# A change to a kernel

A Trainium2 kernel in raw Bass. Each change is traced through the code before it is run; then its result is given, and at the end why.

## The inputs

From the reference program:

~~~python
kernel_name = 'mk_vit_tower_d1_tok_img256_r4_701a72'
~~~

The reference program's inputs, by name, type and shape:

~~~text
x: float32 [2, 1, 1024, 64]
L0_tok_d_gamma_batched: float32 [1024, 1024]
L0_tok_Wq: float32 [64, 64]
L0_tok_bq: float32 [64]
L0_tok_Wk: float32 [64, 64]
L0_tok_bk: float32 [64]
L0_tok_Wv: float32 [64, 64]
L0_tok_bv: float32 [64]
L0_tok_Wo: float32 [64, 64]
L0_tok_bo: float32 [64]
L0_tok_prelu_a: float32 []
L0_attn_E: float32 [64, 256]
L0_attn_Dx: float32 [256, 64]
L0_attn_Dy: float32 [256, 64]
L0_ffn_gate_w: float32 [64, 8]
L0_ffn_gate_b: float32 [8]
L0_ffn_w1: float32 [8, 64, 256]
L0_ffn_b1: float32 [8, 256]
L0_ffn_w2: float32 [8, 256, 64]
L0_ffn_b2: float32 [8, 64]
~~~

## The kernel

This version passes the check below. Parts that the changes do not touch are left out, as marked.

~~~python
import concourse.bass as bass
from concourse import mybir
from contextlib import ExitStack
B, T, D = 2, 1024, 64
N = 256
NE, F = 8, 256
P = 128
NT = T // P
HALF = T // 2
CAP = (5 * B * T) // (4 * NE)
SLOTS = NE * CAP
KS = CAP // 64
PAIRS = NE // 2
DECAY = 0.97
TILE_DECAY = DECAY ** P
WARM = 6
WARM_SCATTER = 50
LN_EPS, L1_EPS = 1e-5, 1e-12
BIG = 1e35
PROJ = [("wq", 2 * D), ("wk", 2 * D), ("wv", D), ("bq", 1), ("bk", 1), ("bv", D)]
PARAMS = [("wo", 2 * D), ("bo", D), ("dxt", N), ("dyt", N), ("et", 2 * D), ("a", 1), ("b1", 2 * NE), ("b2", PAIRS * D), ("gate", 2 * NE), ("gb", NE)]
CONSTS = [("ident", P), ("ident97", P), ("upper", P), ("tri", P), ("near", P), ("prev", P),
          ("grow", 1), ("decay", 1), ("first", NT * NE), ("base", NT * NE), ("halves", 2)]
def place(tau):
    return 2 * (tau % 4) + tau // 4
GROUPS = [(0, 0, 8), (1, 0, 4), (1, 4, 2), (1, 6, 2)]
RECURRENCE = ([("wo", 0, 9), ("prelu", 0, 20), ("centre", 0, 20), ("norm", 0, 30), ("norm", 1, 5), ("vt", 0, 16), ("vt", 1, 6)]
              + [("dx", n, 7) for n in range(4)]
              + [("usum", 0, 10), ("usum", 1, 10), ("clamp", 0, 22), ("beta", 0, 32), ("scan", 0, 13), ("at", 0, 26), ("scan", 1, 13),
                 ("at", 1, 24), ("wt", 0, 7), ("wt", 1, 7)]
              + [("chunk", j, 12) for j in range(NT)] + [("aT", 0, 20)] + [("dy", n, 9) for n in range(4)]
              + [("q", 0, 45), ("q", 1, 20), ("h2", 0, 22), ("h3", 0, 40), ("gate", 0, 30), ("slots", 0, 15)])
EXPERTS = ([("xt", 0, 130), ("up", 0, 25), ("xt", 1, 10), ("up", 1, 25)]
           + sum([[("down", p, 20), ("xt", p + 2, 10), ("up", p + 2, 25)] for p in range(PAIRS - 2)], [])
           + [("down", PAIRS - 2, 20), ("down", PAIRS - 1, 20), ("gather", 0, 0)])
MIXING_START = 10
MIXING_FILL = 14
def mixing_units(b):
    return ([("proj", b, i) for i in range(4)] + [("score", b, 0), ("score", b, 1), ("proj", b, 4)]
            + [("score", b, i) for i in range(2, 2 * NT)])
UNITS = {(b, name, i): n + b * (2 * NT + 5) for b in range(B) for n, (name, _, i) in enumerate(mixing_units(b))}
UNIT_LIST = sum([mixing_units(b) for b in range(B)], [])
def program_order():
    mixing = [[("x", b, 0), ("x", b, 1)] + mixing_units(b) + [("retained", b, 0)] for b in range(B)]
    at, timed = 0, []
    for name, i, share in RECURRENCE + EXPERTS:
        timed.append((at, (name, 0, i)))
        at += share
    at = MIXING_START
    for stage in mixing[1]:
        timed.append((at, stage))
        at += MIXING_FILL
    for name, i, share in RECURRENCE + EXPERTS:
        timed.append((at, (name, 1, i)))
        at += share
        if name == "slots":
            timed.append((at, ("prob", 0, 0)))
            timed.append((at, ("finish", 0, 0)))
    for n in range(1, len(GROUPS)):
        timed.append((at, ("finish", 1, n)))
    return mixing[0] + [stage for _, stage in sorted(timed, key=lambda entry: entry[0])]
ORDER = program_order()
def columns(table):
    at, out = 0, {}
    for name, width in table:
        out[name] = (at, at + width)
        at += width
    return out, at
ACOL, AWIDTH = columns(PROJ)
PCOL, PWIDTH = columns(PARAMS)
CCOL, CWIDTH = columns(CONSTS)
def build(nc, x2, wa, gammaT, params, consts, w1, w2, out, slots_in, slots_out):
    f32, f32r, bf16, i32 = mybir.dt.float32, mybir.dt.float32r, mybir.dt.bfloat16, mybir.dt.int32
    ALU = mybir.AluOpType
    ACT = mybir.ActivationFunctionType
    AX = mybir.AxisListType.X
    ctx = ExitStack()
    with ctx:
        def sb(name, shape, dt=f32):
            return ctx.enter_context(nc.sbuf_tensor(name, shape, dt))
        def pb(name, shape, dt=f32):
            return ctx.enter_context(nc.psum_tensor(name, shape, dt))
        def sem(name):
            return ctx.enter_context(nc.semaphore(name))
        def ts(j):
            return slice(j * P, (j + 1) * P)
        def hs(i):
            return slice(i * HALF, (i + 1) * HALF)
        def both(name, shape, dt=f32):
            return [sb(f"{name}_{b}", shape, dt) for b in range(B)]
        def small(name):
            return [sb(name, [P, NT, D]), small_room(name).rearrange("p (j d) -> p j d", d=D)]
        def flat(name):
            return [sb(name, [P, HALF]), small_room(name)]
        def small_room(name):
            k = small_used[0]
            small_used[0] += 1
            if k < NG:
                return gs[:, k, :]
            if k < NG + 4:
                return x_sb[(k - NG) // 2][:, hs(k % 2)]
            return sb(name + "_1", [P, HALF])[:, :]
        def in_gamma(name, shape, lo, pattern, **sizes):
            chunks = shape[1] * shape[2] // T
            view = gam[:, lo:lo + chunks, :] if pattern is None else gam[:, lo:lo + chunks, :].rearrange("p a t -> p (a t)").rearrange(pattern, **sizes)
            return [sb(name, shape), view]
# ... lines 107 to 113 left out
        par = sb("par", [P, PWIDTH])
        cst = sb("cst", [P, CWIDTH])
        warm = sb("warm", [P, HALF], bf16)
        w1_hilo = sb("w1_hilo", [P, NE, F], f32r)
# ... lines 118 to 129 left out
        hm = hm_all[:, :].rearrange("p (a g c t) -> p a g c t", a=2, g=2, c=2)
# ... lines 131 to 135 left out
        NG = 6
# ... lines 137 to 149 left out
        flat_ = "p a t -> p (a t)"
# ... lines 151 to 156 left out
        h3 = both("h3", [P, NT, D])
# ... lines 158 to 163 left out
        NC = 40
        col_sb = both("col_sb", [P, NC, NT])
        ring2 = pb("S01", [P, T])
        S2 = pb("S2", [P, HALF])
        S = [ring2[:, 0:HALF], ring2[:, HALF:T], S2[:, :]]
        R = pb("R", [P, HALF])
        M0 = [pb("M0", [P, HALF]), S2]
        M3 = [pb("M3", [P, HALF]), R]
        AB = [pb("AB", [P, T]), ring2]
        ABh = [[AB[b][:, 0:HALF], AB[b][:, HALF:T]] for b in range(B)]
        def pcol(name, lo=0, hi=P):
            a, z = PCOL[name]
            return par[lo:hi, a:z]
        def ccol(name):
            a, z = CCOL[name]
            return cst[:, a:z]
        DXB = [[M0[b][:, :], M3[b][:, :], ABh[b][0], ABh[b][1]] for b in range(B)]
        DYB = [[ABh[b][0], ABh[b][1], M0[b][:, :], ABh[b][0]] for b in range(B)]
        XTB = AB[0][:, 0:KS * P]
        UPB = [[M0[0]], [S2, ring2[:, 0:HALF], ring2[:, HALF:T], M0[0]]]
        DNB = [[M3[0][:, 0:CAP]], [R[:, 0:CAP], M3[0][:, 0:CAP]]]
        def over(col, n):
            return col.unsqueeze(2).to_broadcast([P, NT, n])
        d_x = [sem(f"d_x{b}") for b in range(B)]
        d_wa, d_par, d_cst, d_w1, d_w2 = (sem(n) for n in ("d_wa", "d_par", "d_cst", "d_w1", "d_w2"))
        d_gam = [sem(f"d_gam{i}") for i in range(NT)]
        d_zero, d_out = sem("d_zero"), sem("d_out")
        d_scatter = [sem(f"d_scatter{b}") for b in range(B)]
        d_xb = [[sem(f"d_xb{b}{p}") for p in range(PAIRS)] for b in range(B)]
        d_yb = [sem(f"d_yb{b}") for b in range(B)]
        d_gather = [sem(f"d_gather{g}") for g in range(len(GROUPS))]
        s_set = sem("s_set")
        s_bfc = sem("s_bfc")
        s_etc = sem("s_etc")
        s_whi, s_wlo = sem("s_whi"), sem("s_wlo")
# ... lines 199 to 220 left out
        s_h3t, s_h3tev = sem("s_h3t"), sem("s_h3tev")
        s_lg, s_lgev, s_dl, s_ex = sem("s_lg"), sem("s_lgev"), sem("s_dl"), sem("s_ex")
        s_oh, s_cum, s_cumev, s_slot = sem("s_oh"), sem("s_cum"), sem("s_cumev"), sem("s_slot")
        s_xt, s_xthi, s_xtlo = sem("s_xt"), sem("s_xthi"), sem("s_xtlo")
        s_up, s_hma, s_hmd = sem("s_up"), sem("s_hma"), sem("s_hmd")
# ... lines 226 to 229 left out
        SET_WARM, SET_ZERO, SET_BIG = 1, 3, 5
        block = ctx.enter_context(nc.Block())
        @block.sync
        def _(sp):
# ... lines 234 to 237 left out
            sp.dma_start(x_sb[1][:, :], x2[1]).then_inc(d_x[1], 16)
            sp.dma_start(par[:, :], params).then_inc(d_par, 16)
            sp.dma_start(cst[:, :], consts).then_inc(d_cst, 16)
            for g in range(2):
# ... lines 242 to 244 left out
            for b in range(B):
                rows = slots_in[b].rearrange("(p r) d -> p (r d)", p=P)
                for k in range(4):
                    sp.dma_start(rows[:, k * CAP:(k + 1) * CAP], yg[b][:, 0:KS, :].rearrange("p j d -> p (j d)")).then_inc(d_zero, 16)
            for b in range(B):
                sp.wait_ge(d_scatter[b], 16 * NT)
# ... lines 251 to 253 left out
                for p in range(PAIRS):
                    for g in range(2):
                        for twice in range(2):
                            sp.dma_start(xb[p][64 * g:64 * g + 64, :, twice, :], src[g, p]).then_inc(d_xb[b][p], 16)
                dst = slots_out[b].rearrange("(g e p k) d -> g e p (k d)", g=2, e=PAIRS, p=64)
                for p in range(PAIRS):
# ... lines 260 to 262 left out
            for n, (b, first, tiles) in enumerate(GROUPS):
                sp.wait_ge(s_fin, n + 1)
                for f in range(2):
                    lo, hi = f * HALF + first // 2 * P, f * HALF + (first + tiles) // 2 * P
                    sp.dma_start(out[b, lo:hi, :].rearrange("(j p) d -> p j d", p=P),
                                 fin[b][:, first + f:first + tiles:2, :]).then_inc(d_out, 16)
            sp.wait_ge(d_out, 16 * 2 * len(GROUPS))
        @block.gpsimd
        def _(pool):
            nc.gpsimd.memset(warm[:, :], 0.0).then_inc(s_set, 1)
            for b in range(B):
                nc.gpsimd.memset(yg[b][:, :, :], 0.0).then_inc(s_set, 1)
            nc.gpsimd.memset(ones[:, :], 1.0).then_inc(s_set, 1)
            nc.gpsimd.memset(big[:, :], BIG).then_inc(s_set, 1)
            def scaled_l(b, i):
                c = col_sb[b]
                pool.wait_ge(s_cl, b + 1)
                nc.gpsimd.tensor_tensor(lbc[b][:, :, :], hc[b][:, :, :], over(c[:, 21, :], D), ALU.mult).then_inc(s_lb, 1)
                nc.gpsimd.tensor_tensor(lb[b][:, :, :], hc[b][:, :, :], over(c[:, 20, :], D), ALU.mult).then_inc(s_lb, 1)
            def scatter(b, i):
                if b == 0:
                    pool.wait_ge(d_zero, 16 * 4 * B)
                pool.wait_ge(s_slot, b + 1)
                pool.wait_ge(s_h3, b + 1)
                for j in range(NT):
                    nc.gpsimd.indirect_dma_start(
                        slots_in[b], bass.IndirectOffsetOnAxis(ap=slot_i[b][:, j:j + 1], axis=0),
                        h3[b][:, j, :], None, bounds_check=SLOTS - 1, oob_is_err=False).then_inc(d_scatter[b], 16)
            def gather(b, i):
                pool.wait_ge(s_set, SET_ZERO)
                pool.wait_ge(d_zero, 16 * 4 * B)
                pool.wait_ge(d_yb[b], 16 * 2 * PAIRS)
                for n, (gb, first, tiles) in enumerate(GROUPS):
                    if gb != b:
                        continue
                    for j in range(first, first + tiles):
                        nc.gpsimd.indirect_dma_start(
                            yg[b][:, j, :], None, slots_out[b],
                            bass.IndirectOffsetOnAxis(ap=slot_i[b][:, j:j + 1], axis=0),
                            bounds_check=SLOTS - 1, oob_is_err=False).then_inc(d_gather[n], 16)
            def second_copy(b, i):
                if i == 0:
                    pool.wait_ge(s_r, b + 1)
                    nc.gpsimd.tensor_tensor(vn[b][:, :, 1, :], hc[b][:, :, :], over(col_sb[b][:, 4, :], D), ALU.mult).then_inc(s_vn2, 1)
# ... lines 307 to 311 left out
        def _(act):
            fn = nc.scalar.activation
            def split(b, i):
                if b == 0 and i == 0:
                    act.wait_ge(d_wa, 16)
                    fn(wa_hilo[:, :], wa_sb[:, 0:5 * D], ACT.Copy).then_inc(s_whi, 1)
                act.wait_ge(d_x[b], 16)
                if b > 0:
                    act.wait_ge(s_proj, 5 * b)
                fn(x_hi[:, hs(i)], x_sb[b][:, hs(i)], ACT.Copy).then_inc(s_xhi, 1)
            def proj(b, i):
                if i == 4:
                    return
                act.wait_ge(s_proj, 5 * b + i + 1)
                dst, bias = (q_hi, ACOL["bq"][0]) if i % 2 == 0 else (k_hilo, ACOL["bk"][0])
                fn(dst[:, hs(i // 2)], S[UNITS[b, "proj", i] % 3], ACT.Identity, bias=wa_sb[:, bias:bias + 1]).then_inc(s_hi, 1)
            def retained(b, i):
                act.wait_ge(s_gv, NT * (b + 1))
                fn(ret[b][:, :], R[:, :], ACT.Copy).then_inc(s_ret, 1)
                if b == 0:
                    act.wait_ge(d_par, 16)
                    fn(dx_hilo[:, :], pcol("dxt"), ACT.Copy).then_inc(s_whi, 1)
                else:
                    act.wait_ge(d_w1, 32)
                    fn(w1_hilo[:, :, :], w1_raw, ACT.Copy).then_inc(s_whi, 1)
            def half_root(b, k):
                c = col_sb[b]
                act.wait_ge(s_var[k], b + 1)
                fn(c[:, 30 + k, :], c[:, 25 + k, :], ACT.Sqrt, scale=0.25).then_inc(s_root[k], 1)
            def centre(b, i):
                act.wait_ge(s_hc, b + 1)
                fn(sq[b][:, :, :], hc[b][:, :, :], ACT.Square).then_inc(s_hsq, 1)
            def norm(b, k):
                half_root(b, k)
            def vt(b, i):
                act.wait_ge(s_vt, 2 * b + i + 1)
                fn(vh[b][:, hs(i)], ABh[b][i], ACT.Copy).then_inc(s_vhi, 1)
            def dx(b, n):
                act.wait_ge(s_dx, 4 * b + n + 1)
                fn(w[b][:, n % 2, hs(n // 2)], DXB[b][n], ACT.Relu).then_inc(s_u, 1)
            def turned(b, g):
                act.wait_ge(s_wt, 4 * b + g + 1)
                tiles = 2 if g < 3 else 1
                fn(wT[b][:, 2 * g:2 * g + tiles, :].rearrange("p j n -> p (j n)"),
                   ABh[b][g % 2][:, 0:tiles * 2 * P], ACT.Copy).then_inc(s_wtev, 1)
            def chunk(b, j):
                if j in (1, 3):
                    turned(b, j // 2 + 2)
            def aT_(b, i):
                act.wait_ge(s_a, b + 1)
                fn(aT2[b][:, :], M0[b][:, :], ACT.Square).then_inc(s_aev, 1)
                fn(aT[b][:, :], M0[b][:, :], ACT.Copy).then_inc(s_aev, 1)
                half_root(b, 2)
            def q(b, i):
                if i == 0:
                    act.wait_ge(s_q, b + 1)
                    fn(sq[b][:, :, :].rearrange("p j d -> p (j d)"), M3[b][:, :], ACT.Square).then_inc(s_qsq, 1)
                else:
                    half_root(b, 3)
            def h2(b, i):
                act.wait_ge(s_h2, b + 1)
                fn(sq[b][:, :, :], h2c[b][:, :, :], ACT.Square).then_inc(s_h2sq, 1)
            def h3_(b, i):
                half_root(b, 4)
                act.wait_ge(s_h3t, b + 1)
                fn(h3T[b][:, :], ABh[b][0], ACT.Copy).then_inc(s_h3tev, 1)
            act.wait_ge(s_set, SET_WARM)
            fn(junk[:, :], warm[:, 0:1], ACT.Sqrt)
            def slots_split(b, p):
                n = PAIRS * b + p
                act.wait_ge(s_xt, n + 1)
                if n >= 2:
                    act.wait_ge(s_up, 4 * n - 4)
                fn(xbT_hi[:, n % 2, :, :, :].rearrange("d k g s -> d (k g s)"), XTB, ACT.Copy).then_inc(s_xthi, 1)
            def up(b, p):
                n = PAIRS * b + p
                for g in range(2):
                    act.wait_ge(s_up, 4 * n + 2 * g + 1)
                    if n >= 2:
                        act.wait_ge(s_dn, n - 1)
                    a = PCOL["b1"][0] + 2 * (p + PAIRS * g)
                    banks = UPB[b]
                    fn(hm[:, n % 2, g, 0, :], banks[2 * g % len(banks)][:, 0:CAP], ACT.Relu, bias=par[:, a:a + 1]).then_inc(s_hma, 1)
            def slots(b, i):
                if b == B - 1:
                    for a in range(B):
                        act.wait_ge(s_dl, a + 1)
                        fn(ex[a][:, :, :], lg[a][:, :, :], ACT.Exp).then_inc(s_ex, 1)
            mine = {"x": split, "proj": proj, "retained": retained, "centre": centre, "norm": norm, "vt": vt, "dx": dx, "wt": turned,
                    "chunk": chunk, "aT": aT_, "q": q, "h2": h2, "h3": h3_, "slots": slots, "xt": slots_split, "up": up}
            for stage, b, i in ORDER:
                if stage in mine:
                    mine[stage](b, i)
        @block.vector
        def _(dve):
            count = [0]
            def link(ins):
                count[0] += 1
                ins.then_inc(s_chain, 1)
                dve.wait_ge(s_chain, count[0])
            tt, tsc, stt = nc.vector.tensor_tensor, nc.vector.tensor_scalar, nc.vector.scalar_tensor_tensor
            reduce = nc.vector.tensor_reduce
            def inverse_root(b, k, dst, signal=None):
                c = col_sb[b]
                v, half, r0, t = c[:, 25 + k, :], c[:, 30 + k, :], c[:, 35, :], c[:, 36, :]
                dve.wait_ge(s_root[k], b + 1)
                link(nc.vector.reciprocal(r0, half))
                link(tt(t, r0, v, ALU.mult))
                link(stt(t, t, 0.25, half, ALU.mult, ALU.add))
                if signal is None:
                    link(nc.vector.reciprocal(dst, t))
                else:
                    nc.vector.reciprocal(dst, t).then_inc(signal, 1)
                    dve.wait_ge(signal, b + 1)
            def low(dst, src, hi, half=slice(0, P)):
                return tt(dst[half, :], src[half, :], hi[half, :].bitcast(f32), ALU.subtract)
            upper = slice(D, P)
            def split(b, i):
                if b == 0 and i == 0:
                    dve.wait_ge(s_whi, 1)
                    low(wa_hilo[:, :], wa_sb[:, 0:5 * D], wa_hilo[:, :], upper).then_inc(s_wlo, 1)
                dve.wait_ge(s_xhi, 2 * b + i + 1)
                low(x_lo[:, hs(i)], x_sb[b][:, hs(i)], x_hi[:, hs(i)]).then_inc(s_xlo, 1)
# ... lines 435 to 449 left out
            def score(b, i):
                s, f = divmod(i, 2)
                n = 2 * NT * b + i
                dve.wait_ge(d_gam[s], 16)
                dve.wait_ge(s_score, n + 1)
                if n >= NG:
                    dve.wait_ge(s_gv, (n - NG) // 2 + 1)
                tt(gs[:, n % NG, :], S[UNITS[b, "score", i] % 3], gam[:, s, hs(f)], ALU.mult).then_inc(s_gs, 1)
            def retained(b, i):
                if b > 0:
                    dve.wait_ge(s_whi, 3)
                    low(w1_hilo[:, :, :], w1_raw, w1_hilo[:, :, :], upper).then_inc(s_wlo, 1)
                    return
                dve.wait_ge(s_whi, 2)
# ... lines 464 to 472 left out
            def prelu(b, i):
                dve.wait_ge(s_mix, b + 1)
                bo = pcol("bo").unsqueeze(1).to_broadcast([P, NT, D])
                tt(y1[b][:, :, :], M0[b][:, :].rearrange("p (j d) -> p j d", d=D), bo, ALU.add).then_inc(s_y, 1)
                dve.wait_ge(s_y, b + 1)
                link(tsc(y2[b][:, :, :], y1[b][:, :, :], 0.0, pcol("a"), ALU.min, ALU.mult))
                link(stt(h[b][:, :, :], y1[b][:, :, :], 0.0, y2[b][:, :, :], ALU.max, ALU.add))
            def centre(b, i):
                c = col_sb[b]
                link(reduce(c[:, 0, :], h[b][:, :, :], AX, ALU.add))
                link(tsc(c[:, 1, :], c[:, 0, :], 1.0 / D, None, ALU.mult))
                tt(hc[b][:, :, :], h[b][:, :, :], over(c[:, 1, :], D), ALU.subtract).then_inc(s_hc, 1)
            def norm(b, k):
                c = col_sb[b]
                if k == 0:
                    dve.wait_ge(s_hsq, b + 1)
                    link(reduce(c[:, 2, :], sq[b][:, :, :], AX, ALU.add))
                    tsc(c[:, 25, :], c[:, 2, :], 1.0 / D, LN_EPS, ALU.mult, ALU.add).then_inc(s_var[0], 1)
                    tsc(c[:, 3, :], c[:, 2, :], 1.0 / D, None, ALU.mult)
                    dve.wait_ge(s_var[0], b + 1)
                    inverse_root(b, 0, c[:, 4, :], s_r)
                    tt(vn[b][:, :, 0, :], hc[b][:, :, :], over(c[:, 4, :], D), ALU.mult).then_inc(s_vn, 1)
                else:
                    link(tt(c[:, 5, :], c[:, 4, :], c[:, 4, :], ALU.mult))
                    link(tt(c[:, 5, :], c[:, 5, :], c[:, 3, :], ALU.mult))
                    tsc(c[:, 26, :], c[:, 5, :], LN_EPS, None, ALU.add).then_inc(s_var[1], 1)
                    dve.wait_ge(s_var[1], b + 1)
            def vt(b, i):
                dve.wait_ge(s_vhi, 2 * b + i + 1)
                low(vl[b][:, hs(i)], ABh[b][i], vh[b][:, hs(i)]).then_inc(s_vlo, 1)
            def dx(b, n):
                if n % 2 == 0:
                    return
                f = n // 2
                dve.wait_ge(s_u, 4 * b + n + 1)
                tt(yT[b][:, 0, hs(f)], w[b][:, 0, hs(f)], w[b][:, 1, hs(f)], ALU.add).then_inc(s_us, 1)
            def usum(b, i):
                if i == 0:
                    return
                c = col_sb[b]
                inverse_root(b, 1, c[:, 6, :])
                link(tt(c[:, 7, :], c[:, 4, :], c[:, 6, :], ALU.mult))
                dve.wait_ge(s_usum, b + 1)
                cm = c[:, 8, :].rearrange("p (f j) -> p j f", f=2)
                link(tsc(cm, M3[b][:, 0:NT].rearrange("p (j f) -> p j f", f=2), 1.0 / L1_EPS, 1.0, ALU.mult, ALU.min))
                nc.vector.tensor_tensor_scan(c[:, 9, :], ones8[:, :], c[:, 8, :], 0.0, ALU.mult, ALU.add).then_inc(s_cm, 1)
            def clamp(b, i):
                c = col_sb[b]
                U = M3[b][:, 0:NT]
                M = M3[b][:, NT:2 * NT].rearrange("p (f j) -> p j f", f=2)
# ... lines 523 to 528 left out
                link(stt(c[:, 20, :], c[:, 7, :], ccol("grow"), c[:, 11, :], ALU.mult, ALU.mult))
                tsc(c[:, 21, :], c[:, 20, :], TILE_DECAY, None, ALU.mult).then_inc(s_cl, 1)
                link(tsc(c[:, 12, :], c[:, 11, :], ccol("decay"), None, ALU.mult))
            def scan(b, i):
                dve.wait_ge(s_abc, b + 1)
                lo, hi = (1, HALF) if i == 0 else (HALF, T)
                for n in range(2):
                    nc.vector.tensor_tensor_scan(w[b][:, n, lo:hi], AB[b][:, lo - 1:hi - 1], w[b][:, n, lo:hi],
                                                 w[b][:, n, lo - 1:lo], ALU.mult, ALU.add).then_inc(s_w, 1)
            def at(b, i):
                mask = ccol("upper").unsqueeze(1).to_broadcast([P, 4, P])
                dve.wait_ge(s_at, 2 * b + i + 1)
                src = (M0 if i == 0 else M3)[b][:, :].rearrange("p (j t) -> p j t", t=P)
                tt(att[b][:, 4 * i:4 * i + 4, :], src, mask, ALU.mult).then_inc(s_att, 1)
            def chunk(b, j):
                if j == NT - 1:
                    return
                dve.wait_ge(s_c, (NT - 1) * b + j + 1)
                if j == 0:
                    nc.vector.tensor_copy(state[b][:, 1, :], M3[b][:, 0:2 * D]).then_inc(s_st, 1)
                else:
                    dve.wait_ge(s_st, (NT - 1) * b + j)
                    stt(state[b][:, j + 1, :], state[b][:, j, :], TILE_DECAY, M3[b][:, 0:2 * D],
                        ALU.mult, ALU.add).then_inc(s_st, 1)
            def aT_(b, i):
                c = col_sb[b]
                link(tt(c[:, 13, :], c[:, 12, :], c[:, 12, :], ALU.mult))
                dve.wait_ge(s_sa, b + 1)
                tt(c[:, 14, :], c[:, 13, :], M3[b][:, 0:NT], ALU.mult).then_inc(s_saev, 1)
                dve.wait_ge(s_saev, b + 1)
                tsc(c[:, 27, :], c[:, 14, :], 1.0 / D, LN_EPS, ALU.mult, ALU.add).then_inc(s_var[2], 1)
            def dy(b, n):
                dve.wait_ge(s_dy, 4 * b + n + 1)
                stt(yT[b][:, n % 2, hs(n // 2)], DYB[b][n], 0.0, w[b][:, n % 2, hs(n // 2)], ALU.max, ALU.mult).then_inc(s_yy, 1)
            def q(b, i):
                c = col_sb[b]
                if i == 0:
# ... lines 566 to 571 left out
                    link(tt(c[:, 18, :], c[:, 18, :], c[:, 17, :], ALU.mult))
                    tsc(c[:, 28, :], c[:, 18, :], 1.0 / D, LN_EPS, ALU.mult, ALU.add).then_inc(s_var[3], 1)
                    dve.wait_ge(s_var[3], b + 1)
                else:
                    inverse_root(b, 3, c[:, 19, :])
                    link(tt(c[:, 19, :], c[:, 19, :], c[:, 16, :], ALU.mult))
                    tt(pq[b][:, :, :], M3[b][:, :].rearrange("p (j d) -> p j d", d=D), over(c[:, 19, :], D), ALU.mult).then_inc(s_p, 1)
            def h2(b, i):
                c = col_sb[b]
                dve.wait_ge(s_p, b + 1)
                tt(h2c[b][:, :, :], hc[b][:, :, :], pq[b][:, :, :], ALU.add).then_inc(s_h2, 1)
                dve.wait_ge(s_h2sq, b + 1)
                link(reduce(c[:, 22, :], sq[b][:, :, :], AX, ALU.add))
                tsc(c[:, 29, :], c[:, 22, :], 1.0 / D, LN_EPS, ALU.mult, ALU.add).then_inc(s_var[4], 1)
                dve.wait_ge(s_var[4], b + 1)
            def h3_(b, i):
                c = col_sb[b]
                inverse_root(b, 4, c[:, 23, :])
                tt(h3[b][:, :, :], h2c[b][:, :, :], over(c[:, 23, :], D), ALU.mult).then_inc(s_h3, 1)
            def gates(b, i):
                c = col_sb[b]
                dve.wait_ge(s_lg, b + 1)
# ... lines 594 to 606 left out
                link(reduce(c[:, 38, :], key[b][:, :, :], AX, ALU.add))
            def slots(b, i):
                c = col_sb[b]
                dve.wait_ge(s_cum, b + 1)
                v4 = "p (j f) e -> p j f e"
                tt(key[b][:, :, :].rearrange(v4, f=2), M0[b][:, 0:NT * NE].rearrange("p (f j e) -> p j f e", f=2, e=NE),
                   oh[b][:, :, :].rearrange(v4, f=2), ALU.mult).then_inc(s_cumev, 1)
                dve.wait_ge(s_cumev, b + 1)
                link(reduce(c[:, 39, :], key[b][:, :, :], AX, ALU.add))
                link(stt(c[:, 38, :], c[:, 39, :], -1.0, c[:, 38, :], ALU.add, ALU.add))
                link(tsc(c[:, 39, :], c[:, 39, :], float(CAP), float(2 * SLOTS), ALU.is_gt, ALU.mult))
                tt(slot_i[b][:, :], c[:, 38, :], c[:, 39, :], ALU.add).then_inc(s_slot, 1)
            def probabilities(b, i):
                for b in range(B):
                    c = col_sb[b]
                    dve.wait_ge(s_ex, b + 1)
                    link(reduce(c[:, 0, :], ex[b][:, :, :], AX, ALU.add))
                    link(nc.vector.reciprocal(c[:, 2, :], c[:, 0, :]))
                    link(tt(fin[b][:, :, :], h2c[b][:, :, :], over(c[:, 1, :], D), ALU.add))
            def slots_split(b, p):
                n = PAIRS * b + p
                dve.wait_ge(s_xthi, n + 1)
                flat_ = "d k g s -> d (k g s)"
                low(xbT_lo[:, n % 2, :, :, :].rearrange(flat_), XTB, xbT_hi[:, n % 2, :, :, :].rearrange(flat_)).then_inc(s_xtlo, 1)
            def up(b, p):
                n = PAIRS * b + p
                for g in range(2):
                    dve.wait_ge(s_up, 4 * n + 2 * g + 2)
                    if n >= 2:
                        dve.wait_ge(s_dn, n - 1)
                    a = PCOL["b1"][0] + 2 * (p + PAIRS * g) + 1
                    banks = UPB[b]
                    tsc(hm[:, n % 2, g, 1, :], banks[(2 * g + 1) % len(banks)][:, 0:CAP], par[:, a:a + 1], 0.0,
                        ALU.add, ALU.max).then_inc(s_hmd, 1)
            def down(b, p):
                dve.wait_ge(s_dn, PAIRS * b + p + 1)
                if b > 0:
                    dve.wait_ge(d_yb[b - 1], 16 * 2 * PAIRS)
                a = PCOL["b2"][0] + p * D
                b2 = par[:, a:a + D].unsqueeze(1).to_broadcast([P, KS, D])
                src = DNB[b][p % len(DNB[b])].rearrange("p (k d) -> p k d", d=D)
                tt(yb_sb[:, p, :, :], src, b2, ALU.add).then_inc(s_yb, 1)
            def finish(_, n):
                b, first, tiles = GROUPS[n]
                c = col_sb[b]
                t4 = slice(first, first + tiles)
                y, pos, mask, rep = yg[b][:, t4, :], fpos[:, 0:tiles, :], fmask[:, 0:tiles, :], frep[:, 0:tiles, :]
                z = fin[b][:, t4, :]
                dve.wait_ge(d_gather[n], 16 * tiles)
# ... lines 656 to 671 left out
        def _(pe):
            mm = nc.tensor.matmul
            def bank_free(n):
                if n < 3:
                    return
                name, b, i = UNIT_LIST[n - 3]
                if name == "score":
                    pe.wait_ge(s_gs, 2 * NT * b + i + 1)
                elif i == 4:
                    pe.wait_ge(s_v, b + 1)
                else:
                    pe.wait_ge(s_lo, 4 * b + i + 1)
            def twice(dst, hilo, hi, lo):
                mm(dst, hilo, hi, start=True, stop=False)
                return mm(dst, hilo, lo, start=False, stop=True)
# ... lines 687 to 701 left out
            def retained_part(b, s):
                if s == 0:
                    pe.wait_ge(s_v, b + 1)
                if s == 0 and b > 0:
                    pe.wait_ge(s_ret, b)
                pe.wait_ge(s_gs, 16 * b + 2 * s + 2)
                for f in range(2):
                    last = mm(R[D * f:D * f + D, :], v_sb[:, s, :], gs[:, (16 * b + 2 * s + f) % NG, :],
                              start=(s == 0), stop=(s == NT - 1))
                last.then_inc(s_gv, 1)
            def score(b, i):
                s, f = divmod(i, 2)
                if i in (0, 1, NT):
                    pe.wait_ge(s_lo, 4 * b + {0: 2, 1: 3, NT: 4}[i])
                n = UNITS[b, "score", i]
                bank_free(n)
                twice(S[n % 3], k_hilo[:, ts(s)], q_hi[:, hs(f)], q_lo[:, hs(f)]).then_inc(s_score, 1)
                if f == 1 and s >= 1:
                    retained_part(b, s - 1)
            def retained(b, i):
                retained_part(b, NT - 1)
            def wo(b, i):
                pe.wait_ge(s_ret, b + 1)
                if b == 0:
                    pe.wait_ge(d_par, 16)
                    pe.wait_ge(d_cst, 16)
                    pe.wait_ge(s_set, SET_BIG)
                for j in range(4):
                    last = mm(M0[b][:, ts(j)], ret[b][:, ts(j)], pcol("wo"), start=True, stop=True)
                last.then_inc(s_mix, 1)
            def vt(b, i):
                pe.wait_ge(s_vn, b + 1)
                pe.wait_ge(s_vn2, b + 1)
                for tau in range(4 * i, 4 * i + 4):
                    tile = vn[b][:, place(tau), :, :].rearrange("p g d -> p (g d)")
                    last = nc.tensor.transpose(ABh[b][i][:, ts(tau % 4)], tile, ccol("ident"))
                last.then_inc(s_vt, 1)
            def dx(b, n):
                f, c = divmod(n, 2)
                if n == 0:
                    pe.wait_ge(s_wlo, 2)
                    pe.wait_ge(s_y, b + 1)
                if c == 0:
                    pe.wait_ge(s_vlo, 2 * b + f + 1)
                twice(DXB[b][n], dx_hilo[:, ts(c)], vh[b][:, hs(f)], vl[b][:, hs(f)]).then_inc(s_dx, 1)
            def usum(b, i):
                pe.wait_ge(s_us, 2 * b + i + 1)
                pe.wait_ge(s_u, 4 * b + 2)
                for tau in range(4 * i, 4 * i + 4):
                    last = mm(M3[b][:, place(tau):place(tau) + 1], yT[b][:, 0, ts(tau)], ones[:, :], start=True, stop=True)
                if i == 1:
                    last.then_inc(s_usum, 1)
            def clamp(b, i):
                pe.wait_ge(s_cm, b + 1)
                cm, run = col_sb[b][:, 8, :], col_sb[b][:, 9, :]
                mm(M3[b][:, NT:2 * NT], ccol("near"), cm, start=True, stop=False)
                mm(M3[b][:, NT + 1:2 * NT], ccol("prev"), cm[:, 0:NT - 1], start=False, stop=False)
                mm(M3[b][:, NT + 2:2 * NT], big[:, :], run[:, 0:NT - 2], start=False, stop=True).then_inc(s_m, 1)
            def beta(b, i):
                pe.wait_ge(s_beta, b + 1)
                pe.wait_ge(s_u, 4 * b + 4)
                for tau in range(NT):
                    k = place(tau)
                    last = mm(ABh[b][tau // 4][:, ts(tau % 4)], col_sb[b][:, 11, k:k + 1].to_broadcast([P, P]), ccol("ident97"),
                              start=True, stop=True)
                last.then_inc(s_abc, 1)
            def at(b, i):
                pe.wait_ge(s_w, 4 * b + 2 * i + 2)
                if i == 0:
                    pe.wait_ge(s_u, 4 * b + 1)
                if i == 1:
                    pe.wait_ge(s_beta, b + 1)
                for tau in range(4 * i, 4 * i + 4):
                    for c in range(2):
                        last = mm((M0 if i == 0 else M3)[b][:, ts(tau % 4)], w[b][:, c, ts(tau)], w[b][:, c, ts(tau)],
                                  start=(c == 0), stop=(c == 1))
                last.then_inc(s_at, 1)
            def turned(b, g):
                if g >= 2:
                    pe.wait_ge(s_wtev, 4 * b + g - 1)
                else:
                    pe.wait_ge(s_w, 4 * b + 4)
                for j in range(2 * g, min(2 * g + 2, NT - 1)):
                    for c in range(2):
                        at_ = (j % 2) * 2 * P + c * P
                        last = nc.tensor.transpose(ABh[b][g % 2][:, at_:at_ + P], w[b][:, c, ts(j)], ccol("ident"))
                last.then_inc(s_wt, 1)
# ... lines 789 to 811 left out
            def aT_(b, i):
                pe.wait_ge(s_aev, 2 * b + 1)
                pe.wait_ge(s_st, (NT - 1) * (b + 1))
                for j in range(4):
                    last = mm(M3[b][:, 2 * j:2 * j + 2], aT2[b][:, ts(j)], ccol("halves"), start=True, stop=True)
                last.then_inc(s_sa, 1)
            def dy(b, n):
                f, c = divmod(n, 2)
                if n == 0:
                    pe.wait_ge(s_aev, 2 * b + 2)
                    pe.wait_ge(s_wtev, 4 * b + 4)
                if n == 3:
                    pe.wait_ge(s_yy, 4 * b + 1)
                a = PCOL["dyt"][0] + c * P
                mm(DYB[b][n], par[D * f:D * f + D, a:a + P], aT[b][D * f:D * f + D, :], start=True, stop=True).then_inc(s_dy, 1)
            def q(b, i):
                if i == 1:
                    return
                pe.wait_ge(s_etc, 1)
                pe.wait_ge(s_saev, b + 1)
                pe.wait_ge(s_yy, 4 * b + 4)
                for tau in range(NT):
                    for c in range(2):
                        k = place(tau)
                        last = mm(M3[b][:, k * D:(k + 1) * D], yT[b][:, c, ts(tau)], etc[:, c, :], start=(c == 0), stop=(c == 1))
                last.then_inc(s_q, 1)
            def h3_(b, i):
                pe.wait_ge(s_h3, b + 1)
                for j in range(4):
                    last = nc.tensor.transpose(ABh[b][0][:, ts(j)], h3[b][:, 2 * j:2 * j + 2, :].rearrange("p f d -> p (f d)"), ccol("ident"))
                last.then_inc(s_h3t, 1)
            def gates(b, i):
                pe.wait_ge(s_h3tev, b + 1)
                pe.wait_ge(s_p, b + 1)
                pe.wait_ge(s_qsq, b + 1)
                for j in range(4):
                    last = mm(M3[b][:, 2 * j * NE:(2 * j + 2) * NE], h3T[b][:, ts(j)], pcol("gate"), start=True, stop=True)
                last.then_inc(s_lg, 1)
            def slots(b, i):
                pe.wait_ge(s_bfc, 2)
                pe.wait_ge(s_oh, b + 1)
                terms = [(M0[b][:, 0:NT * NE].rearrange("p (f j e) -> p f j e", f=2, e=NE), tri_bf,
                          oh[b][:, :, :].rearrange("p (j f) e -> p f j e", f=2))]
                for tau in range(NT - 1):
                    k, n = place(tau), NT - 1 - tau
                    terms.append((M0[b][:, (tau + 1) * NE:NT * NE].rearrange("p (j e) -> p j e", e=NE), ones_bf,
                                  oh[b][:, k:k + 1, :].to_broadcast([P, n, NE])))
                for a in range(b):
                    for k in range(NT):
                        terms.append((M0[b][:, 0:NT * NE].rearrange("p (j e) -> p j e", e=NE), ones_bf,
                                      oh[a][:, k:k + 1, :].to_broadcast([P, NT, NE])))
                for n, (dst, lhs, rhs) in enumerate(terms):
                    last = mm(dst, lhs[:, :], rhs, start=(n == 0), stop=(n == len(terms) - 1))
                last.then_inc(s_cum, 1)
            pe.wait_ge(s_set, SET_WARM)
            for i in range(WARM):
                mm(M0[0][:, :], warm[:, 0:P], warm[:, :], start=True, stop=True)
            def slots_turned(b, p):
                n = PAIRS * b + p
                if p == 0 and b == 0:
                    pe.wait_ge(s_h3tev, 1)
                if p == 0 and b == B - 1:
                    for i in range(WARM_SCATTER):
                        mm(ring2[:, 0:HALF], warm[:, 0:P], warm[:, :], start=True, stop=True)
                pe.wait_ge(d_xb[b][p], 64)
                if n > 0:
                    pe.wait_ge(s_xtlo, n)
                if n > 0 and b == 0:
                    pe.wait_ge(s_xthi, n)
                for k in range(KS):
                    tile = xb[p][:, k, :, :].rearrange("p g d -> p (g d)")
                    last = nc.tensor.transpose(XTB[:, k * P:(k + 1) * P], tile, ccol("ident"))
                last.then_inc(s_xt, 1)
            def up(b, p):
                n = PAIRS * b + p
                banks = UPB[b]
                if p == 0:
                    pe.wait_ge(s_wlo, 3)
                    pe.wait_ge(s_cumev, b + 1)
                    pe.wait_ge(s_lgev, b + 1)
                if p == 0 and b > 0:
                    pe.wait_ge(s_h3tev, B)
                    pe.wait_ge(s_hma, 2 * PAIRS)
                    pe.wait_ge(s_hmd, 2 * PAIRS)
                pe.wait_ge(s_xtlo, n + 1)
                for g in range(2):
                    for c in range(2):
                        before = 4 * p + 2 * g + c - len(banks)
                        if before >= 0:
                            pe.wait_ge(s_hma if before % 2 == 0 else s_hmd, 2 * PAIRS * b + before // 2 + 1)
                        flat_ = "d k s -> d (k s)"
                        twice(banks[(2 * g + c) % len(banks)][:, 0:CAP], w1_hilo[:, p + PAIRS * g, ts(c)],
                              xbT_hi[:, n % 2, :, g, :], xbT_lo[:, n % 2, :, g, :]).then_inc(s_up, 1)
            def down(b, p):
                n = PAIRS * b + p
                banks = DNB[b]
                if p == 0:
                    pe.wait_ge(d_w2, 16)
                pe.wait_ge(s_hma, 2 * n + 2)
                pe.wait_ge(s_hmd, 2 * n + 2)
                if n >= len(banks):
                    pe.wait_ge(s_yb, n - len(banks) + 1)
                for k in range(KS):
                    for c in range(2):
                        for g in range(2):
                            last = mm(banks[p % len(banks)][64 * g:64 * g + 64, k * D:(k + 1) * D], hm[:, n % 2, g, c, k * D:(k + 1) * D],
                                      w2_sb[:, p + PAIRS * g, c, :], start=(c == 0), stop=(c == 1))
                last.then_inc(s_dn, 1)
            mine = {"proj": proj, "score": score, "retained": retained, "wo": wo, "vt": vt, "dx": dx, "usum": usum, "clamp": clamp,
                    "beta": beta, "at": at, "wt": turned, "chunk": chunk, "aT": aT_, "dy": dy, "q": q, "h3": h3_,
                    "gate": gates, "slots": slots, "xt": slots_turned, "up": up, "down": down}
            for stage, b, i in ORDER:
                if stage in mine:
                    mine[stage](b, i)
def constants(np):
    out = np.zeros((P, CWIDTH), np.float32)
    def put(name, value):
        out[:, CCOL[name][0]:CCOL[name][1]] = value
    s, t = np.arange(P)[:, None], np.arange(P)[None, :]
    put("ident", (s == t))
    put("ident97", DECAY * (s == t))
    put("upper", (s < t))
    put("tri", (s <= t))
    def power(k):
        return np.where(k >= 3, BIG, (DECAY / L1_EPS) ** np.clip(k, 0, 2).astype(np.float64))
    put("near", np.where(s < t, power(t - 1 - s), 0.0))
# ... lines 938 to 945 left out
def kernel(**inputs):
# ... lines 947 to 955 left out
    twice = lambda w: np.concatenate([w, w], axis=0)
# ... lines 957 to 962 left out
    def put(name, value, hi=P):
        params[0:hi, PCOL[name][0]:PCOL[name][1]] = value
    def on_both_halves(w):
        out = np.zeros((2 * w.shape[0], 2 * w.shape[1]), f)
        out[:w.shape[0], :w.shape[1]] = w
        out[w.shape[0]:, w.shape[1]:] = w
        return out
# ... lines 970 to 985 left out
    aps = {n: nc.dram_tensor(n, a.shape, f32, kind="ExternalInput").ap() for n, a in arrays.items()}
    out = nc.dram_tensor("out", (B, T, D), f32, kind="ExternalOutput").ap()
    slots_in = [nc.dram_tensor(f"slots_in{b}", (SLOTS, D), f32, kind="Internal").ap() for b in range(B)]
    slots_out = [nc.dram_tensor(f"slots_out{b}", (SLOTS, D), f32, kind="Internal").ap() for b in range(B)]
# ... lines 990 to 993 left out
~~~

## The check

Each version is built for the chip and then run in the instruction-level simulator with its race detector on. The run must end, and the outputs must be finite and agree with the reference within bounds. A version can fail by a data race, a semaphore race, a deadlock, NaN or inf, wrong values, a read of memory that it has not written, or a refusal by the build. The simulator fills memory that was never written with NaN and refuses most reads of bytes that still belong to an earlier tile. The race detector takes semaphore waits and drains, with what follows from them, as order. Queue order serves between TensorE's matmuls and transposes, except in the row-tile case below; on another engine it does not order a compute instruction's write after an earlier compute instruction's read, whatever the distance. It also counts as data races, when nothing orders them, two engines on one PSUM bank and 32-partition quadrant, reads included; two matmuls from different row tiles of one tiling mode into one bank and quadrant; and two Pool instructions in which different Q7 cores both read or both write the same 16 partitions, the cores being counted from each operand's start partition. A wait on an engine's compute instruction covers its earlier compute instructions. Most reads of SBUF or PSUM bytes last written under another tensor's name are refused, padding included.

## Change 1, to the kernel above

~~~diff
--- before.py
+++ after.py
@@ -30,7 +30,7 @@
                  ("at", 1, 24), ("wt", 0, 7), ("wt", 1, 7)]
               + [("chunk", j, 12) for j in range(NT)] + [("aT", 0, 20)] + [("dy", n, 9) for n in range(4)]
               + [("q", 0, 45), ("q", 1, 20), ("h2", 0, 22), ("h3", 0, 40), ("gate", 0, 30), ("slots", 0, 15)])
-EXPERTS = ([("xt", 0, 130), ("up", 0, 25), ("xt", 1, 10), ("up", 1, 25)]
+EXPERTS = ([("xt", 0, 200), ("up", 0, 25), ("xt", 1, 10), ("up", 1, 25)]
            + sum([[("down", p, 20), ("xt", p + 2, 10), ("up", p + 2, 25)] for p in range(PAIRS - 2)], [])
            + [("down", PAIRS - 2, 20), ("down", PAIRS - 1, 20), ("gather", 0, 0)])
 MIXING_START = 10
~~~

### Trace

1. The diff has one hunk. In `EXPERTS`, the share of `("xt", 0, …)` goes from 130 to 200. No buffer, bank, shape or semaphore count changes. The number feeds `at += share` in `program_order()`, so it moves later stages of `ORDER`, which fixes each engine's instruction sequence. In batch 0, every `EXPERTS` entry after `xt 0` moves by 70, and so do the same entries of batch 1.

2. Positions for batch 0. The `RECURRENCE` shares run: wo to vt 1 end at 106, dx at 134, usum at 154, clamp at 176, beta at 208, scan/at at 284, wt at 298, chunk at 394, aT at 414, dy at 450, q at 515, h2 at 537, h3 at 577, gate at 607, slots at 622. So `xt 0` stays at 622.
   - Old: up0 752, xt1 777, up1 787, down0 812, xt2 832, up2 842, down1 867, xt3 887, up3 897, down2 922, down3 942, gather 962.
   - New: up0 822, xt1 847, up1 857, down0 882, xt2 902, up2 912, down1 937, xt3 957, up3 967, down2 992, down3 1012, gather 1032.

3. Positions for batch 1. `at = MIXING_START`, then 24 stages of 14 (two x, 21 units, retained): 10 + 336 = 346. This is independent of the hunk. Adding the same shares: wo 346, clamp 500, at1 606, chunk 7 at 728, q0 796, q1 841, h2 861, h3 883, gate 923, slots 953. After slots `at` is 968, and there `("prob", 0, 0)` and `("finish", 0, 0)` are appended, then `("xt", 1, 0)` also at 968. up0 of batch 1 goes from 1098 to 1168.

4. Is any batch 0 stage now on the other side of 968? Formerly the last, gather, was at 962, before `finish 0` and `xt 0` of batch 1. Now up3 at 967 is still before, but down2 (992), down3 (1012) and gather (1032) fall after. The margin was 6 and the shift is 70.

5. VectorE: does `finish(_, 0)` wait on something behind it? `GROUPS[0]` is (0, 0, 8), and it runs `dve.wait_ge(d_gather[n], 16 * tiles)`, so 128 on `d_gather[0]`. Only `gather(0)` raises that, and it first runs `pool.wait_ge(d_yb[b], 16 * 2 * PAIRS)`, so 128 on `d_yb[0]`. The printed count and `dst` show two stores for each of four pairs; those of pairs 2 and 3 carry `yb_sb` data. `down(0, 2)` and `down(0, 3)` on VectorE write it and do `.then_inc(s_yb, 1)`, and they are emitted at 992 and 1012, behind `finish`. VectorE's dispatch loop and the SP lines with the store waits are among the left-out lines; the other queues' printed loops follow `ORDER`. With VectorE following it too, the cycle is finish → gather → store of pair 2 → down(0, 2) → finish.

6. TensorE, whose loop `for stage, b, i in ORDER` is printed: the sequence is now xt(0,3), up(0,3), xt(1,0), down(0,2). `slots_turned(1, 0)` does `pe.wait_ge(d_xb[b][p], 64)` on `d_xb[1][0]`. SP issues those loads in its `for b in range(B)` body after batch 0's `slots_out` section. SP would be holding for pair 2's `s_yb`, which needs `s_dn` at 3, from `down(0, 2)` behind the wait. `down` on VectorE prints `dve.wait_ge(s_dn, PAIRS * b + p + 1)`. This is a second cycle, subject only to the left-out SP wait, and correct passing code needs such a wait before storing `yb_sb`.

7. Could anything free these waits? `d_gather[0]` has one incrementer, the eight indirect DMAs of `gather(0)`, and the Pool waits at 128 on `d_yb[0]` before issuing them. Compute queues run in order: the Trainium skill's PSUM page calls ScalarE, VectorE and GpSimdE queues strict FIFO, so a blocked wait on VectorE lets nothing behind pass.

8. Remaining crossings before 968: does the later up0 of batch 0 collide with batch 1's recurrence? Batch 0 experts use `M0[0]`, `M3[0]` and `AB[0]`; batch 1 uses S2, R and `ring2`. These are separate PSUM tensors. `hm` reuse still waits `s_dn, n - 1` with unchanged order inside batch 0: down0 882 before up2 912, down1 937 before up3 967. The PE waits of up0 (`s_wlo` 3, set at stage 332) are met earlier. No earlier fault appears in the printed lines.

9. Weighing: a race or wrong value would need a run reaching batch 0's last two pairs. Before that, VectorE is forecast to stop in `finish(0)` and TensorE in `slots_turned(1, 0)`, on every schedule, since the queue contents are fixed. The forecast is a deadlock.

Verdict before the run: it deadlocks (chance of passing: 3 in 100).

### Result

The version deadlocked.

~~~text
DeadlockException: Deadlock detected!
simulate(): machine quiescent with 15 timeline(s) still parked — deadlock:
  Core 0: DVE waits for PL, PL waits for SP, SP waits for DVE.
  Core 0: DVE is stuck at I-1067 (TensorTensor, kernel.py:656): d_gather0 (Sem129) is 0 and must be >= 128. PL I-224 (DMACopy, kernel.py:299) would add 16, but comes 1 instruction after I-223, where PL is stuck; 7 more instructions would add to it.
  Core 0: PL i
~~~

## Trying a fix

Steps 5 and 6 found this fault: DVE at I-1067 reads `d_gather0` as 0 against 128, PL is held one instruction ahead of the first of the eight gathers, and SP waits for DVE. The repair must put batch 0's `down` and `gather` before both `finish` and `("xt", 1, 0)`.

~~~diff
--- before.py
+++ after.py
@@ -55,4 +55,5 @@
         at += share
         if name == "slots":
+            at += 70
             timed.append((at, ("prob", 0, 0)))
             timed.append((at, ("finish", 0, 0)))
~~~

Batch 1's slots stays at 953, but prob, finish and xt 0 move from 968 to 1038, behind batch 0's down3 at 1012 and gather at 1032. The old margin of 6 and the share of 200 both stand. VectorE had already passed batch 1's slots in the failing run. Batch 0's last downs now follow those slots, on separate PSUM tensors; the remaining risk is a race there through a left-out line or buffer alias. Chance of passing: 92 in 100.

The patched version passed the check.

The pass confirms that restoring the order removes the deadlock; the patched version was not run on a chip. It cures the fault and keeps the share of 200. "The repair must put" is too strong for `gather`, which no step needs before `finish` or `xt`. Only the last `down`, 44 positions late, must come first. The 70 delays `prob` and batch 1's experts further in `ORDER`. Raising `MIXING_START` by 70, untested, is another place.

## Why change 1 failed

The rule is an in-order queue: the skill's PSUM page calls VectorE's queue strict FIFO, so a wait there must not precede work that its own release needs, directly or through other queues. Before the change the last `down` of batch 0, at 942, came ahead of 968, and this protected `finish`. A chip would hang too, since the hang page lists unsatisfiable semaphore waits as a cause; not run.

The trace in hindsight. The forecast was right, and step 5 decided it. Step 1 overstates one point: SP's printed block runs its own loops and does not read `ORDER`, so the share does not move SP's sequence, and step 6 in fact uses those loops. Step 4's margin of 6 belongs to gather, which is issued on Pool and not on the queue of `finish`, so its crossing 968 would not by itself close the cycle; the deciding last `down` had 26. Steps 5 and 6 rested on SP's unprinted store wait, and step 5 on VectorE's unprinted loop; Pool's loop is unprinted as well. The message settles that SP waits for VectorE, though the printed part does not name the semaphore. Step 6's TensorE cycle does not appear in the printed part. The patched version has neither order: `finish(0)` and `xt` of batch 1 stand at 1038, after the last `down` of batch 0 at 1012.

To carry over. When a change moves shares in a timed list that fixes queue order, recompute every entry that the shift can carry past a fixed neighbour. Check on each in-order engine that no blocking wait now precedes the work that, directly or through other queues, must satisfy it.
